# A change to a kernel

A Trainium2 kernel in Tile for eight cores. Each change is traced through the code before it is run; then its result is given, and at the end why.

## The inputs

From the reference program:

~~~python
kernel_name = 'mk_adj_ffn_d1_adj_r2_ceec9e'
~~~

The reference program's inputs, by name, type and shape, before any split over the cores:

~~~text
x: bfloat16 [8192, 128]
adj: bfloat16 [8192, 8192]
L0_gnn_W: bfloat16 [128, 128]
L0_gnn_B: bfloat16 [128]
L0_ffn_gate_w: bfloat16 [128, 16]
L0_ffn_gate_b: bfloat16 [16]
L0_ffn_w1: bfloat16 [16, 128, 256]
L0_ffn_b1: bfloat16 [16, 256]
L0_ffn_w2: bfloat16 [16, 256, 128]
L0_ffn_b2: bfloat16 [16, 128]
L0_ffn_gamma: bfloat16 [128]
L0_ffn_beta: bfloat16 [128]
~~~

## The kernel

This version passes the check below. Parts that the changes do not touch are left out, as marked.

~~~python
import math
from contextlib import ExitStack
import numpy as np
import concourse.bass as bass
from concourse import mybir
BF = mybir.dt.bfloat16
F16 = mybir.dt.float16
F32 = mybir.dt.float32
I16 = mybir.dt.int16
U16 = mybir.dt.uint16
U32 = mybir.dt.uint32
A = mybir.AluOpType
AF = mybir.ActivationFunctionType
N = 8192
D = 128
E = 16
F = 256
ROWS = [384, 384, 256]
BASE = [sum(ROWS[:b]) for b in range(len(ROWS))]
NB = len(ROWS)
CJ = {512: 8, 384: 8, 256: 8, 128: 16}
SUB = 1
EPS = 1e-5
S = 4096.0
KREC = 32500.0
SQ2 = math.sqrt(2.0)
RSQ_BATCHES = [[(0, 0), (0, 1), (0, 2), (0, 3)], [(1, 0), (1, 1), (1, 2)], [(2, 0), (2, 1), (2, 2)]]
RSQ_OF = {k: i for i, group in enumerate(RSQ_BATCHES) for k in group}
class Plan:
    LAG = 0.12
    def __init__(self, slots):
        self.ops, self.free = {}, dict(slots)
    def add(self, name, engines, deps, prio, emit, take=(), give=(), table=None, after=0.0):
        assert name not in self.ops, name
        self.ops[name] = dict(name=name, engines=dict(engines), deps=list(deps), prio=prio, emit=emit,
                              take=list(take), give=list(give), table=table, after=after)
    def run(self):
        done, idle, table = {}, {}, None
        order, free, returns = [], dict(self.free), []
        waiting = dict(self.ops)
        for o in waiting.values():
            for e in o["engines"]:
                idle[e] = 0.0
            assert all(d in self.ops for d in o["deps"]), (o["name"], o["deps"])
        now = 0.0
        while waiting:
            for r in [r for r in returns if r[0] <= now]:
                returns.remove(r)
                free[r[1]] += 1
            started = True
            while started:
                started = False
                for e in idle:
                    if idle[e] > now:
                        continue
                    best = None
                    for o in waiting.values():
                        if e not in o["engines"] or o["after"] > now:
                            continue
                        if any(d not in done or done[d] + self.LAG > now for d in o["deps"]):
                            continue
                        if any(free[t] < o["take"].count(t) for t in o["take"]):
                            continue
                        dur = o["engines"][e]
                        if any(max(idle[f], now) + o["engines"][f] < now + dur for f in o["engines"] if f != e):
                            continue
                        key = (o["prio"], o["name"])
                        if o["table"] not in (None, table) and table is not None:
                            key = (o["prio"] + 12, o["name"])
                        if best is None or key < best[0]:
                            best = (key, o, dur)
                    if best is None:
                        continue
                    _, o, dur = best
                    if o["table"] is not None:
                        dur += 1.3 * (o["table"] != table)
                        table = o["table"]
                    end = now + dur
                    idle[e] = end
                    done[o["name"]] = end
                    for t in o["take"]:
                        free[t] -= 1
                    returns += [(end + self.LAG, t) for t in o["give"]]
                    order.append((now, o, e))
                    del waiting[o["name"]]
                    started = True
            times = [t for t in idle.values() if t > now] + [t + self.LAG for t in done.values() if t + self.LAG > now]
            times += [r[0] for r in returns if r[0] > now] + [o["after"] for o in waiting.values() if o["after"] > now]
            if waiting:
                assert times, ("stuck", [o["name"] for o in waiting.values()][:20], free)
                now = min(times)
        return order
def input_shard_spec():
    return {"adj": (("core_a", "core_b", "hbm"), None)}
def kernel(tc, ins, outs):
    nc = tc.nc
    out = outs[0]
# ... lines 98 to 112 left out
    sel_d = nc.inline_tensor(sel_np.reshape(E, E * D), name="sel_d")
    iota_d = nc.inline_tensor(iota_np, name="iota_d")
    ident_d = nc.inline_tensor(np.eye(D, dtype=np.float32), name="ident_d")
    gt_d = [nc.dram_tensor(f"gt_d{b}", [E, ROWS[b]], F16) for b in range(NB)]
    with ExitStack() as ctx:
        cp = ctx.enter_context(tc.sbuf_pool(name="consts", bufs=1))
        rp = ctx.enter_context(tc.sbuf_pool(name="rp", bufs=6))
        ep = ctx.enter_context(tc.sbuf_pool(name="ep", bufs=3))
        wp = ctx.enter_context(tc.sbuf_pool(name="wp", bufs=8))
        fp = ctx.enter_context(tc.sbuf_pool(name="fp", bufs=2))
        hp_ = ctx.enter_context(tc.sbuf_pool(name="hp_", bufs=3))
        sp = ctx.enter_context(tc.sbuf_pool(name="sp", bufs=3))
        pag = ctx.enter_context(tc.psum_pool(name="pag", bufs=1))
        pst = ctx.enter_context(tc.psum_pool(name="pst", bufs=2))
        ph = ctx.enter_context(tc.psum_pool(name="ph", bufs=4))
        po = ctx.enter_context(tc.psum_pool(name="po", bufs=1))
        def cj(b):
            return CJ[ROWS[b]]
        def load_chunk(b, c):
            r = rp.tile([128, cj(b), ROWS[b]], BF, name="r")
            w = cj(b) * 128
            nc.sync.dma_start_transpose(
                out=r[:], in_=adj[BASE[b]:BASE[b] + ROWS[b], c * w:(c + 1) * w])
            return r
        lctx = ExitStack()
        lnp = lctx.enter_context(tc.sbuf_pool(name="lnp", bufs=1))
        rtiles = {}
        w1 = lnp.tile([D, E, F], BF, name="w1")
        xT = lnp.tile([128, N], BF, name="xT")
        w2 = cp.tile([128, E, 2, D], BF, name="w2")
        xown = cp.tile([128, 8, D], BF, name="xown")
        cmat = cp.tile([D, D], BF, name="cmat")
        nc.gpsimd.dma_start(out=cmat[:], in_=cmat_d[:, :])
        dmat = cp.tile([D, D], BF, name="dmat")
        nc.gpsimd.dma_start(out=dmat[:], in_=dmat_d[:, :])
        e127 = cp.tile([1, D], BF, name="e127")
        nc.gpsimd.dma_start(out=e127[:], in_=e127_d[:, :])
        W = cp.tile([D, D], BF, name="W")
        nc.scalar.dma_start(out=W[:], in_=ins["L0_gnn_W"][:, :])
        gw = cp.tile([D, E], BF, name="gw")
        nc.scalar.dma_start(out=gw[:], in_=ins["L0_ffn_gate_w"][:, :])
        brow = cp.tile([1, D], BF, name="brow")
        nc.scalar.dma_start(out=brow[:], in_=ins["L0_gnn_B"][:].unsqueeze(0))
        gbb = cp.tile([128, E], F32, name="gbb")
        nc.gpsimd.dma_start(out=gbb[:], in_=ins["L0_ffn_gate_b"][:].partition_broadcast(128))
        iota = cp.tile([D, E], U32, name="iota")
        nc.scalar.dma_start(out=iota[:], in_=iota_d[:, :])
        ident = cp.tile([D, D], F32, name="ident")
        nc.scalar.dma_start(out=ident[:], in_=ident_d[:, :])
        b1 = cp.tile([E, F], F16, name="b1")
        nc.gpsimd.dma_start(out=b1[:], in_=ins["L0_ffn_b1"][:, :])
        sel = cp.tile([E, E, D], F16, name="sel")
        nc.gpsimd.dma_start(out=sel[:], in_=sel_d[:, :].rearrange("k (e m) -> k e m", e=E))
        b2 = cp.tile([E, D], F16, name="b2")
        nc.gpsimd.dma_start(out=b2[:], in_=ins["L0_ffn_b2"][:, :])
        gam = cp.tile([128, D], F32, name="gam")
        nc.gpsimd.dma_start(out=gam[:], in_=ins["L0_ffn_gamma"][:].partition_broadcast(128))
        bet = cp.tile([128, D], F32, name="bet")
        nc.gpsimd.dma_start(out=bet[:], in_=ins["L0_ffn_beta"][:].partition_broadcast(128))
        def const(shape, v, dt, name):
            t = cp.tile(shape, dt, name=name)
            nc.gpsimd.memset(t[:], v)
            return t
        col = const([128, 1], 1.0 / D, BF, "col")
        epsb = const([128, 1], EPS, F32, "epsb")
        tiny = const([128, 1], 1e-6 / S, F32, "tiny")
        mhalf = const([128, 4], -0.5, F32, "mhalf")
        ee = const([128, 4], math.e, F32, "ee")
        zero = const([128, 1], 0.0, F32, "zero")
        offb = const([128, 1], SQ2 * 8.0 / S, F32, "offb")
        warmup = const([128, 1], 1.0, F32, "warmup")
        nc.scalar.activation(out=warmup[:], in_=warmup[:], func=AF.Abs_reciprocal_sqrt, bias=epsb[:])
        gbp = None
        env = {}
        plan = Plan(dict(r=6, x0=3, w=8, agg=1, st=2, h=4, o=1, xg=2, hs=3, sq=2, xrs=1, fin=1, ln=1))
        DVE, ACT, POOL, PE, SP = "DVE", "ACT", "POOL", "PE", "SP"
        VE = {DVE: nc.vector, POOL: nc.gpsimd}
        def tt2(n):
            return n / 1920 + 0.08
        def ts4(n):
            return n / 3840 + 0.08
        def p1(n):
            return n / 960 + 0.07
        def act(n):
            return n / 1200 + 0.1
        def pool(n):
            return n / 1150 + 0.1
        def mm(n, k=1):
            return k * (n / 2400 * 1.35 + 0.02)
        chunks = [(b, c) for b in range(NB) for c in range(64 // cj(b))]
        index = {k: i for i, k in enumerate(chunks)}
        def add_chunk(b, c):
            k, g = (b, c), 10 * index[(b, c)]
            shape = [128, cj(b), ROWS[b]]
            n = cj(b) * ROWS[b]
            def ld(e):
                env["r", k] = load_chunk(b, c)
            plan.add(("r", k), {SP: n / 1130 + 0.1}, [], g - 200, ld, take=["r"], after=0.0)
            rd = plan_delay(("r", k), 2.0)
            if k in RSQ_OF:
                def rsq(e):
                    env["w", k] = wp.tile(shape, F16, name="w")
                    nc.scalar.activation(out=env["w", k][:], in_=env["r", k][:], func=AF.Abs_reciprocal_sqrt, scale=1.0 / S, bias=tiny[:])
                def uu(e):
                    nc.vector.tensor_tensor(out=env["r", k][:].bitcast(I16), in0=env["w", k][:], in1=env["w", k][:], op=A.mult)
                group = RSQ_BATCHES[RSQ_OF[k]]
                lead = 10 * index[group[0]]
                plan.add(("rsq", k), {ACT: act(n)}, [rd], lead - 60 + index[k] * 0.01, rsq, take=["w"], table=15)
                plan.add(("u", k), {DVE: tt2(n)}, [("rsq", k)], g + 1, uu)
                off, bias = S + 8.0, offb
            else:
                def x0(e):
                    env["x0", k] = ep.tile(shape, BF, name="x0")
                    nc.gpsimd.tensor_scalar(out=env["x0", k][:].bitcast(U16), in0=env["r", k][:].bitcast(U16), scalar1=-1.0, scalar2=KREC, op0=A.mult, op1=A.add)
                def t1(e):
                    nc.vector.tensor_tensor(out=env["r", k][:].bitcast(F16), in0=env["r", k][:], in1=env["x0", k][:], op=A.mult)
                def t2(e):
                    t = env["r", k][:].bitcast(F16)
                    VE[e].tensor_scalar(out=t, in0=t, scalar1=-S, scalar2=2.0017 * S, op0=A.mult, op1=A.add)
                def t3(e):
                    r = env["r", k][:]
                    nc.vector.tensor_tensor(out=r.bitcast(I16), in0=env["x0", k][:], in1=r.bitcast(F16), op=A.mult)
                plan.add(("x0", k), {POOL: pool(n)}, [rd], g, x0, take=["x0"])
                plan.add(("t1", k), {DVE: tt2(n)}, [("x0", k)], g + 1, t1)
                plan.add(("t2", k), {DVE: ts4(n)}, [("t1", k)], g + 1, t2)
                plan.add(("u", k), {DVE: tt2(n)}, [("t2", k)], g + 1, t3, give=["x0"])
                off, bias = S, zero
            def v(e):
                u = env["r", k][:].bitcast(I16)
                VE[e].tensor_scalar(out=u, in0=u, scalar1=1.0, scalar2=-off, op0=A.mult, op1=A.add)
            def derf(e):
                if k not in RSQ_OF:
                    env["w", k] = wp.tile(shape, F16, name="w")
                nc.scalar.activation(out=env["w", k][:], in_=env["r", k][:].bitcast(U16), func=AF.Derivative_Erf, scale=SQ2 / S, bias=bias[:])
            def mms(e):
                if c == 0:
                    env["agg", b] = pag.tile([128, ROWS[b]], F32, name="agg")
                if k == chunks[-1]:
                    nc.gpsimd.tensor_copy(out=mine1[:, W1COLS:W1COLS + 1], in_=env["w", k][:, 0, 0:1])
                for i in range(cj(b)):
                    jt = c * cj(b) + i
                    nc.tensor.matmul(out=env["agg", b][:], lhsT=env["y"][:, jt, :], rhs=env["w", k][:, i, :], start=(jt == 0), stop=(jt == 63))
            plan.add(("v", k), {DVE: ts4(n), POOL: pool(n)}, [("u", k)], g + 1, v)
            plan.add(("derf", k), {ACT: act(n)}, [("v", k)], g + 2, derf, take=[] if k in RSQ_OF else ["w"], give=["r"], table=17)
            prev = [("mm", chunks[index[k] - 1])] if c else []
            ys = [("yev", t) for t in range(c * cj(b) // 4, (c + 1) * cj(b) // 4)] if b == 0 else [("yev", 15)]
            plan.add(("mm", k), {PE: mm(ROWS[b], cj(b))}, [("derf", k)] + prev + ys, g + 3, mms,
                     take=["agg"] if c == 0 else [], give=["w"])
        def plan_delay(name, d):
            plan.add(("lag", name), {("lag", name): d}, [name], 0, lambda e: None)
            return ("lag", name)
        def add_ln1():
            def ldx(e):
                nc.sync.dma_start_transpose(out=xT[:], in_=x[:, :])
            plan.add("xT", {SP: 7.2}, [("r", chunks[3])], -190, ldx)
            rd = plan_delay("xT", 2.0)
            env["y"] = cp.tile([128, 64, D], F16, name="y")
            env["rstd"] = cp.tile([128, 64], F32, name="rstd")
            def cps(t):
                def f(e):
                    if t == 0:
                        env["mps"] = pst.tile([128, 64], F32, name="mps", tag="st")
                    env["cps", t] = ph.tile([128, 512], F32, name="cps", tag="h")
                    nc.tensor.matmul(out=env["cps", t][:], lhsT=cmat[:], rhs=xT[:, t * 512:(t + 1) * 512], start=True, stop=True)
                return f
            def sq(t):
                def f(e):
                    env["sq", t] = sp.tile([128, 512], BF, name="sq", bufs=2)
                    nc.scalar.activation(out=env["sq", t][:], in_=env["cps", t][:], func=AF.Square)
                return f
            def var(t):
                def f(e):
                    for k in range(4):
                        nc.tensor.matmul(out=env["mps"][:, t * 4 + k:t * 4 + k + 1], lhsT=env["sq", t][:, k * 128:(k + 1) * 128], rhs=col[:], start=True, stop=True)
                return f
            for t in range(16):
                plan.add(("cps", t), {PE: 0.43}, [rd], -100 + t, cps(t), take=["h"] + (["st"] if t == 0 else []))
                plan.add(("sq", t), {ACT: 0.48}, [("cps", t)], -90, sq(t), take=["sq"], give=["h"])
                plan.add(("var", t), {PE: 0.3}, [("sq", t)], -95, var(t), give=["sq"])
            def rstd(e):
                nc.scalar.activation(out=env["rstd"][:], in_=env["mps"][:], func=AF.Abs_reciprocal_sqrt, bias=epsb[:])
            plan.add("rstd", {ACT: 0.2}, [("var", t) for t in range(16)], -80, rstd, give=["st"], table=15)
            def yps(t):
                def f(e):
                    env["yps", t] = ph.tile([128, 4, D], F32, name="yps", tag="h")
                    for k in range(4):
                        nc.tensor.matmul(out=env["yps", t][:, k, :], lhsT=xT[:, (t * 4 + k) * 128:(t * 4 + k + 1) * 128], rhs=cmat[:], start=True, stop=True)
                return f
            def yev(t):
                def f(e):
                    y, ps, rs = env["y"], env["yps", t], env["rstd"]
                    if e == ACT:
                        for k in range(4):
                            nc.scalar.activation(out=y[:, t * 4 + k, :], in_=ps[:, k, :], func=AF.Copy, scale=rs[:, t * 4 + k:t * 4 + k + 1])
                    else:
                        nc.vector.tensor_tensor(out=y[:, t * 4:t * 4 + 4, :], in0=ps[:], in1=rs[:, t * 4:t * 4 + 4].unsqueeze(2).to_broadcast([128, 4, D]), op=A.mult)
                    nc.gpsimd.memset(y[:, t * 4:t * 4 + 4, D - 1:D], 1.0)
                return f
            for t in range(16):
                plan.add(("yps", t), {PE: 0.4}, [rd] + [("cps", 15)], -70 + t, yps(t), take=["h"])
                plan.add(("yev", t), {DVE: 0.61, ACT: 1.1}, [("yps", t), "rstd"], -60 + 4 * t, yev(t), give=["h"])
        def add_fold():
            def ldw1(e):
                nc.sync.dma_start(out=w1[:], in_=ins["L0_ffn_w1"][:, :, :].rearrange("e d f -> d e f"))
            def ldxo(e):
                for b in range(NB):
                    ns = ROWS[b] // 128
                    nc.sync.dma_start(
                        out=xown[:, BASE[b] // 128:BASE[b] // 128 + ns, :],
                        in_=x[bass.ds(pid * 1024 + BASE[b], ROWS[b]), :].rearrange("(p s) d -> p s d", s=ns))
            def ldw2(e):
                nc.sync.dma_start(out=w2[:], in_=ins["L0_ffn_w2"][:, :, :].rearrange("e (f g) h -> f e g h", g=2))
            plan.add("w1", {SP: 3.2}, [("r", chunks[6])], -200, ldw1)
            plan.add("xo", {SP: 1.2}, ["w1"], -200, ldxo)
            plan.add("w2", {SP: 3.2}, [("r", chunks[7])], -200, ldw2)
            w1d, xod, w2d = plan_delay("w1", 2.0), plan_delay("xo", 2.0), plan_delay("w2", 2.0)
            env["Wc"] = cp.tile([D, D], F32, name="Wc")
            env["gwc"] = cp.tile([D, E], F32, name="gwc")
            env["w1c"] = cp.tile([D, E, 2, 128], F16, name="w1c")
            def wps(e):
                env["wps"] = po.tile([D, D], F32, name="wps", tag="o")
                nc.tensor.matmul(out=env["wps"][:], lhsT=dmat[:], rhs=W[:], start=True, stop=False)
                nc.tensor.matmul(out=env["wps"][:], lhsT=e127[:], rhs=brow[:], start=False, stop=True)
            def wev(e):
                nc.scalar.activation(out=env["Wc"][:], in_=env["wps"][:], func=AF.Copy, scale=math.sqrt(math.pi) / 2)
            def gps(e):
                env["gps"] = po.tile([D, E], F32, name="gps", tag="o")
                nc.tensor.matmul(out=env["gps"][:], lhsT=cmat[:], rhs=gw[:], start=True, stop=True)
            def gev(e):
                nc.vector.tensor_copy(out=env["gwc"][:], in_=env["gps"][:])
            plan.add("wps", {PE: 0.3}, [], 0, wps, take=["o"], after=9.0)
            plan.add("wev", {ACT: 0.2}, ["wps"], 0, wev, give=["o"])
            plan.add("gps", {PE: 0.3}, ["wev"], 0, gps, take=["o"])
            plan.add("gev", {DVE: 0.1}, ["gps"], 0, gev, give=["o"])
            def b1s(e):
                nc.gpsimd.tensor_scalar(out=b1[:], in0=b1[:], scalar1=1.0 / D, scalar2=0.0, op0=A.mult, op1=A.add)
            plan.add("b1s", {POOL: 0.4}, [], 0, b1s, after=6.0)
            def p1f(k):
                def f(e):
                    env["p1", k] = ph.tile([D, 2, F], F32, name="p1", tag="h")
                    for j in range(2):
                        nc.tensor.matmul(out=env["p1", k][:, j, :], lhsT=cmat[:], rhs=w1[:, 2 * k + j, :], start=True, stop=False)
                        nc.tensor.matmul(out=env["p1", k][:, j, :], lhsT=sel[:, 2 * k + j, :], rhs=b1[:], start=False, stop=True)
                return f
            def p1e(k):
                def f(e):
                    o, i = env["w1c"][:, 2 * k:2 * k + 2, :, :], env["p1", k][:].rearrange("d e (p g) -> d e g p", g=2)
                    if e == ACT:
                        nc.scalar.activation(out=o, in_=i, func=AF.Copy)
                    else:
                        nc.vector.tensor_copy(out=o, in_=i)
                return f
            for k in range(E // 2):
                plan.add(("p1", k), {PE: 0.8}, [w1d, "b1s"], 60 + k, p1f(k), take=["h"])
                plan.add(("p1e", k), {ACT: 0.48, DVE: 0.61}, [("p1", k)], 60 + k, p1e(k), give=["h"])
            def fold_end(e):
                nonlocal gbp
                lctx.close()
                gbp = ctx.enter_context(tc.sbuf_pool(name="gbp", bufs=1))
            plan.add("folded", {"none": 0.01}, [("p1e", k) for k in range(E // 2)] + [("yev", t) for t in range(16)], 0, fold_end)
            return xod, w2d
        W1COLS = BASE[NB - 1]
        mine1 = cp.tile([128, W1COLS + 2], BF, name="mine1")
        mine2 = cp.tile([128, 1024 - W1COLS], BF, name="mine2")
        nc.gpsimd.memset(mine1[:, W1COLS + 1:], 0.0)
        def add_ffn(b, xod, w2d):
            last = b == NB - 1
            R = ROWS[b]
            ns = R // 128
            s0 = BASE[b] // 128
            p0 = 10 * (index[(b, 0)] + 64 // cj(b))
            pc = p0 - 60
            pl = p0 + (70 if b == 0 else 100)
            if last:
                pc, pl = p0 - 60, p0 + 150
            T = {}
            def al(key, shape, dt, bufs=None, pool=sp):
                T[key] = pool.tile(shape, dt, name=key) if bufs is None else pool.tile(shape, dt, name=key, bufs=bufs)
                return T[key]
            def st(name, engines, deps, emit, pr=0.0, take=(), give=()):
                plan.add((name, b), engines, [d if not (isinstance(d, str) and (d, b) in plan.ops) else (d, b) for d in deps], pr, emit, take=take, give=give)
            def f_aggs(e):
                o = al("aggs", [128, R], F32, bufs=1)
                if e == ACT:
                    nc.scalar.activation(out=o[:], in_=env["agg", b][:], func=AF.Copy)
                else:
                    nc.vector.tensor_copy(out=o[:], in_=env["agg", b][:])
            st("aggs", {ACT: act(R), DVE: p1(R)}, [("mm", chunks[index[(b, 0)] + 64 // cj(b) - 1])], f_aggs, pc, give=["agg"])
            def f_x1p(e):
                T["x1p"] = pst.tile([128, ns, D], F32, name="x1p", tag="st")
                for s in range(ns):
                    nc.tensor.matmul(out=T["x1p"][:, s, :], lhsT=T["aggs"][:, s::ns], rhs=env["Wc"][:], start=True, stop=True)
            st("x1p", {PE: 0.3 * ns}, ["aggs", "wev"], f_x1p, pc, take=["st"])
            def f_x1(e):
                al("x1", [128, ns, D], F32)
                nc.vector.tensor_tensor(out=T["x1"][:], in0=T["x1p"][:], in1=xown[:, s0:s0 + ns, :], op=A.add)
            st("x1", {DVE: p1(R)}, ["x1p", xod], f_x1, pc, give=["st"])
            def f_xr(e):
                T["xr"] = pst.tile([128, ns, 128], F32, name="xr", tag="st")
                for s in range(ns):
                    nc.tensor.transpose(out=T["xr"][:, s, :], in_=T["x1"][:, s, :], identity=ident[:])
            st("xr", {PE: 0.25 * ns}, ["x1"], f_xr, pc, take=["st"])
            def f_xrs(e):
                al("xrs", [128, ns, 128], F32, bufs=1)
                if e == ACT:
                    nc.scalar.activation(out=T["xrs"][:], in_=T["xr"][:], func=AF.Copy)
                else:
                    nc.vector.tensor_copy(out=T["xrs"][:], in_=T["xr"][:])
            st("xrs", {ACT: act(R), DVE: p1(R)}, ["xr"], f_xrs, pc, take=["xrs"], give=["st"])
            def f_lg(e):
                T["lg"] = pst.tile([128, ns, E], F32, name="lg", tag="st")
                for s in range(ns):
                    nc.tensor.matmul(out=T["lg"][:, s, :], lhsT=T["xrs"][:, s, :], rhs=env["gwc"][:], start=True, stop=True)
            st("lg", {PE: 0.35 * ns}, ["xrs", "gev"], f_lg, pc, take=["st"], give=["xrs"])
            def stats_ops(src, tag, shift, deps, pr):
                def f_bn(e):
                    a = al(tag + "st", [128, ns, 6], F32)
                    m = al(tag + "mv", [128, ns, 2], F32)
                    for s in range(ns):
                        nc.vector.bn_stats(out=a[:, s, :], in_=T[src][:, s, :])
                    for s in range(ns):
                        nc.vector.bn_aggr(out=m[:, s, :], in_=a[:, s, :])
                    rs = al(tag + "rs", [128, ns], F32)
                    nc.vector.tensor_scalar(out=rs[:], in0=m[:, :, 1], scalar1=EPS, scalar2=None, op0=A.add)
                def f_pow(e):
                    nc.gpsimd.tensor_tensor(out=T[tag + "rs"][:], in0=T[tag + "rs"][:], in1=mhalf[:, 0:ns], op=A.pow)
                def f_nm(e):
                    nm = al(tag + "nm", [128, ns], F32)
                    VE[e].tensor_tensor(out=nm[:], in0=T[tag + "mv"][:, :, 0], in1=T[tag + "rs"][:], op=A.mult)
                    VE[e].tensor_scalar(out=nm[:], in0=nm[:], scalar1=-1.0, scalar2=shift, op0=A.mult, op1=A.add)
                st(tag + "bn", {DVE: 0.28 * ns + 0.3}, deps, f_bn, pr)
                st(tag + "pow", {POOL: 0.3 + 0.2 * ns}, [tag + "bn"], f_pow, pr)
                st(tag + "nm", {DVE: 0.3, POOL: 0.35}, [tag + "pow"], f_nm, pr)
            stats_ops("x1", "a", 1.0, ["x1"], pc)
            def f_h2(s):
                def f(e):
                    if s == 0:
                        al("h2", [128, ns, D], F32)
                    VE[e].tensor_scalar(out=T["h2"][:, s, :], in0=T["x1"][:, s, :], scalar1=T["ars"][:, s:s + 1], scalar2=T["anm"][:, s:s + 1], op0=A.mult, op1=A.add)
                return f
            for s in range(ns):
                st("h2%d" % s, {DVE: 0.26, POOL: 0.43}, ["anm"] + (["h20"] if s else []), f_h2(s), pc + 1)
            def f_top(e):
                lgs = al("lgs", [128, ns, E], F32)
                m8 = al("m8", [128, ns, 8], F32)
                for s in range(ns):
                    nc.vector.scalar_tensor_tensor(out=lgs[:, s, :], in0=T["lg"][:, s, :], scalar=T["ars"][:, s:s + 1], in1=gbb[:], op0=A.mult, op1=A.add)
                for s in range(ns):
                    nc.vector.max(out=m8[:, s, :], in_=lgs[:, s, :])
                pe = al("pe", [128, ns], F32)
                nc.vector.tensor_tensor(out=pe[:], in0=m8[:, :, 1], in1=m8[:, :, 0], op=A.subtract)
            def f_idx(e):
                i8 = al("i8", [128, ns, 8], U32)
                for s in range(ns):
                    nc.vector.max_index(out=i8[:, s, :], in_max=T["m8"][:, s, :], in_values=T["lgs"][:, s, :])
                oh = al("oh", [128, ns, 2, E], F32)
                nc.vector.tensor_tensor(out=oh[:], in0=iota[:].unsqueeze(1).unsqueeze(1).to_broadcast([128, ns, 2, E]),
                                        in1=i8[:, :, 0:2].unsqueeze(3).to_broadcast([128, ns, 2, E]), op=A.is_equal)
            def f_pp(e):
                nc.gpsimd.tensor_tensor(out=T["pe"][:], in0=ee[:, 0:ns], in1=T["pe"][:], op=A.pow)
            def f_G(e):
                G = al("G", [128, ns, E], F32)
                for s in range(ns):
                    nc.vector.scalar_tensor_tensor(out=G[:, s, :], in0=T["oh"][:, s, 1, :], scalar=T["pe"][:, s:s + 1], in1=T["oh"][:, s, 0, :], op0=A.mult, op1=A.add)
            def f_gT(e):
                T["gT"] = pst.tile([E, ns, 128], F32, name="gT", tag="st")
                for s in range(ns):
                    nc.tensor.transpose(out=T["gT"][:, s, :], in_=T["G"][:, s, :], identity=ident[:])
            def f_GT(e):
                GT = al("GT", [E, R], F16)
                i = T["gT"][:].rearrange("e s q -> e (s q)")
                if e == ACT:
                    nc.scalar.activation(out=GT[:], in_=i, func=AF.Copy)
                else:
                    nc.vector.tensor_copy(out=GT[:], in_=i)
            def f_inv(e):
                inv = al("inv", [128, ns], F32)
                nc.vector.tensor_scalar(out=inv[:], in0=T["pe"][:], scalar1=1.0, scalar2=None, op0=A.add)
                nc.vector.reciprocal(out=inv[:], in_=inv[:])
# ... lines 492 to 498 left out
            def f_hT(e):
                T["hT"] = pst.tile([128, ns, 128], F32, name="hT", tag="st")
                for s in range(ns):
                    nc.tensor.transpose(out=T["hT"][:, s, :], in_=T["h2"][:, s, :], identity=ident[:])
            def f_hTh(e):
                hTh = al("hTh", [128, R], F16)
                i = T["hT"][:].rearrange("p s q -> p (s q)")
                if e == ACT:
                    nc.scalar.activation(out=hTh[:], in_=i, func=AF.Copy)
                else:
                    nc.vector.tensor_copy(out=hTh[:], in_=i)
            st("hT", {PE: 0.25 * ns}, ["h2%d" % s for s in range(ns)], f_hT, pc + 2, take=["st"])
            st("hTh", {ACT: act(R), DVE: p1(R)}, ["hT"], f_hTh, pc + 2, give=["st"])
            def f_x1b(e):
                VE[e].tensor_tensor(out=T["x1"][:], in0=T["x1"][:], in1=bet[:].unsqueeze(1).to_broadcast([128, ns, D]), op=A.add)
            st("x1b", {POOL: R * 2.4 / 960 + 0.1}, ["xr"] + ["h2%d" % s for s in range(ns)], f_x1b, pl)
            if last:
                def f_warm(e):
                    T["warm"] = ph.tile([128, 512], F32, name="warm", tag="h")
                    for _ in range(8):
                        nc.tensor.matmul(out=T["warm"][:], lhsT=cmat[:], rhs=w2[:, 0:2], start=True, stop=True)
                st("warm", {PE: 3.0}, ["lg"], f_warm, pc, take=["h"], give=["h"])
                gready = "GT"
            else:
                def f_gd(e):
                    nc.sync.dma_start(out=gt_d[b][:, :], in_=T["GT"][:])
                def f_GB(e):
                    T["GB"] = gbp.tile([128, E, R], F16, name="GB")
                    nc.sync.dma_start(out=T["GB"][:], in_=gt_d[b][:, :].rearrange("e r -> (e r)").partition_broadcast(128).rearrange("p (e r) -> p e r", e=E))
# ... lines 528 to 530 left out
            FB = 512 // R if R <= 256 else 1
            def f_ob(e):
                T["ops"] = po.tile([D, R], F32, name="ops", tag="o")
                nc.tensor.matmul(out=T["ops"][:], lhsT=b2[:], rhs=T["GT"][:], start=True, stop=False)
            st("ob", {PE: mm(R)}, ["GT"], f_ob, pl - 1, take=["o"])
            def f_gb(g):
                def f(e):
                    T["gb", g] = ph.tile([128, 2, R], F32, name="gb", tag="h")
                    for k in range(2):
                        nc.tensor.matmul(out=T["gb", g][:, k, :], lhsT=sel[:, 2 * g + k, :], rhs=T["GT"][:], start=True, stop=True)
                return f
            def f_xg(g):
                def f(e):
                    T["xg", g] = fp.tile([128, 2, R], F16, name="xg")
                    i = T["gb", g][:] if last else T["GB"][:, 2 * g:2 * g + 2, :]
                    nc.vector.tensor_tensor(out=T["xg", g][:], in0=i, in1=T["hTh"][:].unsqueeze(1).to_broadcast([128, 2, R]), op=A.mult)
                return f
            def f_hp(x_, f0):
                def f(e):
                    hp = T["hp", x_, f0] = ph.tile([128, FB, R], F32, name="hp", tag="h")
                    for j in range(FB):
                        nc.tensor.matmul(out=hp[:, j, :], lhsT=env["w1c"][:, x_, f0 + j, :], rhs=T["xg", x_ // 2][:, x_ % 2, :], start=True, stop=True)
                return f
            def f_re(x_, f0):
                def f(e):
                    h = T["hs", x_, f0] = hp_.tile([128, FB, R], BF, name="h")
                    if e == DVE:
                        nc.vector.tensor_scalar(out=h[:], in0=T["hp", x_, f0][:], scalar1=0.0, scalar2=None, op0=A.max)
                    else:
                        nc.scalar.activation(out=h[:], in_=T["hp", x_, f0][:], func=AF.Relu)
                return f
            def f_mo(x_, f0):
                def f(e):
                    for j in range(FB):
                        nc.tensor.matmul(out=T["ops"][:], lhsT=w2[:, x_, f0 + j, :], rhs=T["hs", x_, f0][:, j, :], start=False, stop=(x_ == E - 1 and f0 + j == 1))
                return f
# ... lines 567 to 578 left out
            def f_osb(e):
                al("osb", [D, R], F32, bufs=1)
                if e == ACT:
                    nc.scalar.activation(out=T["osb"][:], in_=T["ops"][:], func=AF.Copy)
                else:
                    nc.vector.tensor_copy(out=T["osb"][:], in_=T["ops"][:])
            def f_mo2(e):
                T["mo"] = pst.tile([128, ns, D], F32, name="mo", tag="st")
                for s in range(ns):
                    nc.tensor.transpose(out=T["mo"][:, s, :], in_=T["osb"][:, s * 128:(s + 1) * 128], identity=ident[:])
            def f_yy(e):
                al("yy", [128, ns, D], F32, bufs=1)
                for s in range(ns):
                    nc.vector.scalar_tensor_tensor(out=T["yy"][:, s, :], in0=T["mo"][:, s, :], scalar=T["inv"][:, s:s + 1], in1=T["h2"][:, s, :], op0=A.mult, op1=A.add)
            pf = pl + 33
            st("osb", {ACT: act(R), DVE: p1(R)}, [prev], f_osb, pf, take=["fin"], give=["o"])
            st("mo", {PE: 0.25 * ns}, ["osb"], f_mo2, pf, take=["st"])
            st("yy", {DVE: 0.2 * ns}, ["mo", "inv"], f_yy, pf, give=["st"])
            stats_ops("yy", "b", 0.0, ["yy"], pf)
            def f_z(s):
                def f(e):
                    VE[e].tensor_scalar(out=T["yy"][:, s, :], in0=T["yy"][:, s, :], scalar1=T["brs"][:, s:s + 1], scalar2=T["bnm"][:, s:s + 1], op0=A.mult, op1=A.add)
                return f
            for s in range(ns):
                st("z%d" % s, {DVE: 0.26, POOL: 0.43}, ["bnm"], f_z(s), pf)
            def f_ga(e):
                VE[e].tensor_tensor(out=T["yy"][:], in0=T["yy"][:], in1=gam[:].unsqueeze(1).to_broadcast([128, ns, D]), op=A.mult)
            def f_fin(e):
                m, c0 = (mine2, s0 * D - W1COLS) if last else (mine1, s0 * D)
                VE[e].tensor_tensor(out=m[:, c0:c0 + ns * D], in0=T["yy"][:].rearrange("p s d -> p (s d)"), in1=T["x1"][:].rearrange("p s d -> p (s d)"), op=A.add)
            both = {DVE: p1(R), POOL: R * 2.4 / 960 + 0.1}
            st("ga", both, ["z%d" % s for s in range(ns)], f_ga, pf)
            st("fin", both, ["ga", "x1b"], f_fin, pf, give=["fin"])
        def gather(every, mine):
            with tc.collective(replica_groups=[list(range(8))], shared_outs=[every[:]], sems=1) as cc:
                (recv,) = cc.sems
                cc.remote_dma_broadcast_einops(every[:], mine[:], remote_sem=recv, repeat="R p f -> S p R f")
                cc.wait_inc(recv, 16, acquire=[every[:]])
        def store(every, b, c0):
            ns = ROWS[b] // 128
            for rr in range(2):
                eng = nc.sync if rr else nc.scalar
                ov = out[:, :].rearrange("(r q) d -> r q d", r=8)[rr * 4:(rr + 1) * 4, BASE[b]:BASE[b] + ROWS[b], :].rearrange("r (p s) d -> p r (s d)", s=ns)
                eng.dma_start(out=ov, in_=every[:, rr * 4:(rr + 1) * 4, c0:c0 + ns * D])
        def gather1(e):
            env["every1"] = gbp.tile([128, 8, W1COLS + 2], BF, name="every1")
            gather(env["every1"], mine1)
        def stores1(e):
            for b in range(NB - 1):
                store(env["every1"], b, BASE[b])
        for k in chunks:
            add_chunk(*k)
        add_ln1()
        xod, w2d = add_fold()
        for b in range(NB):
            add_ffn(b, xod, w2d)
        plan.add("gather1", {POOL: 5.0}, [("fin", b) for b in range(NB - 1)] + [("mm", chunks[-1]), ("pp", NB - 1)], 5000, gather1)
        plan.add("stores1", {"out": 5.0}, ["gather1"], 5000, stores1)
        ET = mybir.EngineType
        with tc.manual_schedule(engines={ET.Activation, ET.DVE, ET.PE, ET.Pool}):
            _ord = plan.run()
            print("PLAN", [(round(t, 1), o["name"], e) for t, o, e in _ord if o["name"][0] in ("aggs", "GT", "osb", "fin") or o["name"] in ("rstd","gather1")])
            for t, o, e in _ord:
                o["emit"](e)
        every2 = gbp.tile([128, 8, 1024 - W1COLS], BF, name="every2")
        gather(every2, mine2)
        store(every2, NB - 1, 0)
~~~

## The check

Each version is built for the chip and then run in the instruction-level simulator with its race detector on. The run must end, and the outputs must be finite and agree with the reference within bounds. A version can fail by a data race, a semaphore race, a deadlock, NaN or inf, wrong values, a read of memory that it has not written, or a refusal by the build. The simulator fills memory that was never written with NaN and refuses most reads of bytes that still belong to an earlier tile. Tile gives a tile its slot at its first write; tiles of one tag take their slots in the order in which the code first writes them, while other ready work may be reordered; a deadlock over slots is found when the kernel is built. The race detector takes semaphore waits and drains, with what follows from them, as order. Queue order serves between TensorE's matmuls and transposes, except in the row-tile case below; on another engine it does not order a compute instruction's write after an earlier compute instruction's read, whatever the distance. It also counts as data races, when nothing orders them, two engines on one PSUM bank and 32-partition quadrant, reads included; two matmuls from different row tiles of one tiling mode into one bank and quadrant; and two Pool instructions in which different Q7 cores both read or both write the same 16 partitions, the cores being counted from each operand's start partition. A wait on an engine's compute instruction covers its earlier compute instructions. Most reads of SBUF or PSUM bytes last written under another tensor's name are refused, padding included.

## Change 1, to the kernel above

~~~diff
--- before.py
+++ after.py
@@ -1,4 +1,6 @@
+import heapq
 import math
+import random
 from contextlib import ExitStack
 import numpy as np
 import concourse.bass as bass
@@ -24,71 +26,101 @@
 S = 4096.0
 KREC = 32500.0
 SQ2 = math.sqrt(2.0)
-RSQ_BATCHES = [[(0, 0), (0, 1), (0, 2), (0, 3)], [(1, 0), (1, 1), (1, 2)], [(2, 0), (2, 1), (2, 2)]]
+TUNE = dict(xt=3, derf0=1, first=4, batch=[3, 3], start=[0, 0], lead=60, pc=[-60, -60, -60], pl=[70, 100, 150],
+            yev=-60, fold=60, bias=1.0, seed=0, amp=0.0, v=0.0, g1=0, r=6, x0=3, w=8)
+RSQ_BATCHES = ([[(0, c)] for c in range(TUNE["first"])]
+               + [[(b + 1, TUNE["start"][b] + c) for c in range(TUNE["batch"][b])] for b in range(2) if TUNE["batch"][b]])
 RSQ_OF = {k: i for i, group in enumerate(RSQ_BATCHES) for k in group}
 class Plan:
     LAG = 0.12
     def __init__(self, slots):
-        self.ops, self.free = {}, dict(slots)
-    def add(self, name, engines, deps, prio, emit, take=(), give=(), table=None, after=0.0):
+        self.ops, self.free, self.rng = {}, dict(slots), random.Random(TUNE["seed"])
+    def add(self, name, engines, deps, prio, emit, take=(), give=(), table=None, after=0.0, batch=None):
         assert name not in self.ops, name
-        self.ops[name] = dict(name=name, engines=dict(engines), deps=list(deps), prio=prio, emit=emit,
-                              take=list(take), give=list(give), table=table, after=after)
+        self.ops[name] = dict(name=name, engines=dict(engines), deps=list(deps), prio=prio, emit=emit, take=list(take),
+                              give=list(give), table=table, after=after, batch=batch, key=(prio + TUNE["amp"] * self.rng.random(), len(self.ops)))
     def run(self):
-        done, idle, table = {}, {}, None
-        order, free, returns = [], dict(self.free), []
-        waiting = dict(self.ops)
-        for o in waiting.values():
+        order, free, table, now = [], dict(self.free), None, 0.0
+        unmet = {n: len(set(o["deps"])) for n, o in self.ops.items()}
+        users = {n: [] for n in self.ops}
+        idle, ready, left = {}, {}, {}
+        events = [(0.0, 0, "go", None)]
+        count = 1
+        def post(t, kind, what):
+            nonlocal count
+            heapq.heappush(events, (t, count, kind, what))
+            count += 1
+        for n, o in self.ops.items():
+            for d in set(o["deps"]):
+                users[d].append(n)
             for e in o["engines"]:
-                idle[e] = 0.0
-            assert all(d in self.ops for d in o["deps"]), (o["name"], o["deps"])
-        now = 0.0
-        while waiting:
-            for r in [r for r in returns if r[0] <= now]:
-                returns.remove(r)
-                free[r[1]] += 1
+                idle.setdefault(e, 0.0)
+                ready.setdefault(e, {})
+            if o["batch"] is not None:
+                left.setdefault(o["batch"], set()).add(n)
+            if not unmet[n]:
+                post(o["after"], "ready", n)
+        current = None
+        todo = len(self.ops)
+        while todo:
+            assert events, ("stuck", now, [n for e in ready for n in ready[e]][:20], free)
+            now = events[0][0]
+            while events and events[0][0] <= now:
+                _, _, kind, what = heapq.heappop(events)
+                if kind == "ready":
+                    for e in self.ops[what]["engines"]:
+                        ready[e][what] = self.ops[what]
+                elif kind == "slot":
+                    free[what] += 1
             started = True
             while started:
                 started = False
                 for e in idle:
-                    if idle[e] > now:
+                    if idle[e] > now or not ready[e]:
                         continue
-                    best = None
-                    for o in waiting.values():
-                        if e not in o["engines"] or o["after"] > now:
-                            continue
-                        if any(d not in done or done[d] + self.LAG > now for d in o["deps"]):
-                            continue
+                    for o in sorted(ready[e].values(), key=lambda o: o["key"]):
                         if any(free[t] < o["take"].count(t) for t in o["take"]):
                             continue
-                        dur = o["engines"][e]
-                        if any(max(idle[f], now) + o["engines"][f] < now + dur for f in o["engines"] if f != e):
+                        dur, other = o["engines"][e], None
+                        if len(o["engines"]) > 1:
+                            for f, alt in o["engines"].items():
+                                if f != e:
+                                    queue = sum(p["engines"][f] for p in ready[f].values() if p["key"] < o["key"])
+                                    if max(idle[f], now) + TUNE["bias"] * queue + alt < now + dur:
+                                        other = f
+                        if other is not None:
                             continue
-                        key = (o["prio"], o["name"])
-                        if o["table"] not in (None, table) and table is not None:
-                            key = (o["prio"] + 12, o["name"])
-                        if best is None or key < best[0]:
-                            best = (key, o, dur)
-                    if best is None:
+                        if o["batch"] is not None and current != o["batch"]:
+                            group = left[o["batch"]]
+                            if current is not None or any(n not in ready[e] for n in group) or free["w"] < len(group):
+                                continue
+                        if o["table"] == 17 and current is not None:
+                            continue
+                        break
+                    else:
                         continue
-                    _, o, dur = best
+                    if o["batch"] is not None:
+                        left[o["batch"]].discard(o["name"])
+                        current = o["batch"] if left[o["batch"]] else None
                     if o["table"] is not None:
                         dur += 1.3 * (o["table"] != table)
                         table = o["table"]
                     end = now + dur
                     idle[e] = end
-                    done[o["name"]] = end
+                    order.append((now, o, e))
+                    todo -= 1
+                    for f in o["engines"]:
+                        del ready[f][o["name"]]
                     for t in o["take"]:
                         free[t] -= 1
-                    returns += [(end + self.LAG, t) for t in o["give"]]
-                    order.append((now, o, e))
-                    del waiting[o["name"]]
+                    post(end, "go", None)
+                    for t in o["give"]:
+                        post(end + self.LAG, "slot", t)
+                    for n in users[o["name"]]:
+                        unmet[n] -= 1
+                        if not unmet[n]:
+                            post(max(end + self.LAG, self.ops[n]["after"]), "ready", n)
                     started = True
-            times = [t for t in idle.values() if t > now] + [t + self.LAG for t in done.values() if t + self.LAG > now]
-            times += [r[0] for r in returns if r[0] > now] + [o["after"] for o in waiting.values() if o["after"] > now]
-            if waiting:
-                assert times, ("stuck", [o["name"] for o in waiting.values()][:20], free)
-                now = min(times)
         return order
 def input_shard_spec():
     return {"adj": (("core_a", "core_b", "hbm"), None)}
@@ -116,9 +148,9 @@
     gt_d = [nc.dram_tensor(f"gt_d{b}", [E, ROWS[b]], F16) for b in range(NB)]
     with ExitStack() as ctx:
         cp = ctx.enter_context(tc.sbuf_pool(name="consts", bufs=1))
-        rp = ctx.enter_context(tc.sbuf_pool(name="rp", bufs=6))
-        ep = ctx.enter_context(tc.sbuf_pool(name="ep", bufs=3))
-        wp = ctx.enter_context(tc.sbuf_pool(name="wp", bufs=8))
+        rp = ctx.enter_context(tc.sbuf_pool(name="rp", bufs=TUNE["r"]))
+        ep = ctx.enter_context(tc.sbuf_pool(name="ep", bufs=TUNE["x0"]))
+        wp = ctx.enter_context(tc.sbuf_pool(name="wp", bufs=TUNE["w"]))
         fp = ctx.enter_context(tc.sbuf_pool(name="fp", bufs=2))
         hp_ = ctx.enter_context(tc.sbuf_pool(name="hp_", bufs=3))
         sp = ctx.enter_context(tc.sbuf_pool(name="sp", bufs=3))
@@ -184,7 +216,7 @@
         nc.scalar.activation(out=warmup[:], in_=warmup[:], func=AF.Abs_reciprocal_sqrt, bias=epsb[:])
         gbp = None
         env = {}
-        plan = Plan(dict(r=6, x0=3, w=8, agg=1, st=2, h=4, o=1, xg=2, hs=3, sq=2, xrs=1, fin=1, ln=1))
+        plan = Plan(dict(r=TUNE["r"], x0=TUNE["x0"], w=TUNE["w"], agg=1, st=2, h=4, o=1, xg=2, hs=3, sq=4, xrs=1, fin=1, ln=1))
         DVE, ACT, POOL, PE, SP = "DVE", "ACT", "POOL", "PE", "SP"
         VE = {DVE: nc.vector, POOL: nc.gpsimd}
         def tt2(n):
@@ -198,7 +230,7 @@
         def pool(n):
             return n / 1150 + 0.1
         def mm(n, k=1):
-            return k * (n / 2400 * 1.35 + 0.02)
+            return k * n / 2000
         chunks = [(b, c) for b in range(NB) for c in range(64 // cj(b))]
         index = {k: i for i, k in enumerate(chunks)}
         def add_chunk(b, c):
@@ -217,7 +249,7 @@
                     nc.vector.tensor_tensor(out=env["r", k][:].bitcast(I16), in0=env["w", k][:], in1=env["w", k][:], op=A.mult)
                 group = RSQ_BATCHES[RSQ_OF[k]]
                 lead = 10 * index[group[0]]
-                plan.add(("rsq", k), {ACT: act(n)}, [rd], lead - 60 + index[k] * 0.01, rsq, take=["w"], table=15)
+                plan.add(("rsq", k), {ACT: act(n)}, [rd], lead - TUNE["lead"] + index[k] * 0.01, rsq, take=["w"], table=15, batch=RSQ_OF[k])
                 plan.add(("u", k), {DVE: tt2(n)}, [("rsq", k)], g + 1, uu)
                 off, bias = S + 8.0, offb
             else:
@@ -252,8 +284,8 @@
                 for i in range(cj(b)):
                     jt = c * cj(b) + i
                     nc.tensor.matmul(out=env["agg", b][:], lhsT=env["y"][:, jt, :], rhs=env["w", k][:, i, :], start=(jt == 0), stop=(jt == 63))
-            plan.add(("v", k), {DVE: ts4(n), POOL: pool(n)}, [("u", k)], g + 1, v)
-            plan.add(("derf", k), {ACT: act(n)}, [("v", k)], g + 2, derf, take=[] if k in RSQ_OF else ["w"], give=["r"], table=17)
+            plan.add(("v", k), {DVE: ts4(n), POOL: pool(n)}, [("u", k)], g + 1 + TUNE["v"], v)
+            plan.add(("derf", k), {ACT: act(n)}, [("v", k)] + (["rstd"] if b == 0 and c < TUNE["derf0"] else []), g + 2, derf, take=[] if k in RSQ_OF else ["w"], give=["r"], table=17)
             prev = [("mm", chunks[index[k] - 1])] if c else []
             ys = [("yev", t) for t in range(c * cj(b) // 4, (c + 1) * cj(b) // 4)] if b == 0 else [("yev", 15)]
             plan.add(("mm", k), {PE: mm(ROWS[b], cj(b))}, [("derf", k)] + prev + ys, g + 3, mms,
@@ -264,7 +296,7 @@
         def add_ln1():
             def ldx(e):
                 nc.sync.dma_start_transpose(out=xT[:], in_=x[:, :])
-            plan.add("xT", {SP: 7.2}, [("r", chunks[3])], -190, ldx)
+            plan.add("xT", {SP: 7.2}, [("r", chunks[TUNE["xt"]])], -1000, ldx)
             rd = plan_delay("xT", 2.0)
             env["y"] = cp.tile([128, 64, D], F16, name="y")
             env["rstd"] = cp.tile([128, 64], F32, name="rstd")
@@ -277,7 +309,7 @@
                 return f
             def sq(t):
                 def f(e):
-                    env["sq", t] = sp.tile([128, 512], BF, name="sq", bufs=2)
+                    env["sq", t] = sp.tile([128, 512], BF, name="sq", bufs=4)
                     nc.scalar.activation(out=env["sq", t][:], in_=env["cps", t][:], func=AF.Square)
                 return f
             def var(t):
@@ -288,7 +320,7 @@
             for t in range(16):
                 plan.add(("cps", t), {PE: 0.43}, [rd], -100 + t, cps(t), take=["h"] + (["st"] if t == 0 else []))
                 plan.add(("sq", t), {ACT: 0.48}, [("cps", t)], -90, sq(t), take=["sq"], give=["h"])
-                plan.add(("var", t), {PE: 0.3}, [("sq", t)], -95, var(t), give=["sq"])
+                plan.add(("var", t), {PE: 0.15}, [("sq", t)], -105, var(t), give=["sq"])
             def rstd(e):
                 nc.scalar.activation(out=env["rstd"][:], in_=env["mps"][:], func=AF.Abs_reciprocal_sqrt, bias=epsb[:])
             plan.add("rstd", {ACT: 0.2}, [("var", t) for t in range(16)], -80, rstd, give=["st"], table=15)
@@ -310,7 +342,7 @@
                 return f
             for t in range(16):
                 plan.add(("yps", t), {PE: 0.4}, [rd] + [("cps", 15)], -70 + t, yps(t), take=["h"])
-                plan.add(("yev", t), {DVE: 0.61, ACT: 1.1}, [("yps", t), "rstd"], -60 + 4 * t, yev(t), give=["h"])
+                plan.add(("yev", t), {DVE: 0.61, ACT: 1.1}, [("yps", t), "rstd"], TUNE["yev"] + 4 * t, yev(t), give=["h"])
         def add_fold():
             def ldw1(e):
                 nc.sync.dma_start(out=w1[:], in_=ins["L0_ffn_w1"][:, :, :].rearrange("e d f -> d e f"))
@@ -363,8 +395,8 @@
                         nc.vector.tensor_copy(out=o, in_=i)
                 return f
             for k in range(E // 2):
-                plan.add(("p1", k), {PE: 0.8}, [w1d, "b1s"], 60 + k, p1f(k), take=["h"])
-                plan.add(("p1e", k), {ACT: 0.48, DVE: 0.61}, [("p1", k)], 60 + k, p1e(k), give=["h"])
+                plan.add(("p1", k), {PE: 0.8}, [w1d, "b1s"], TUNE["fold"] + k, p1f(k), take=["h"])
+                plan.add(("p1e", k), {ACT: 0.48, DVE: 0.61}, [("p1", k)], TUNE["fold"] + k, p1e(k), give=["h"])
             def fold_end(e):
                 nonlocal gbp
                 lctx.close()
@@ -381,10 +413,8 @@
             ns = R // 128
             s0 = BASE[b] // 128
             p0 = 10 * (index[(b, 0)] + 64 // cj(b))
-            pc = p0 - 60
-            pl = p0 + (70 if b == 0 else 100)
-            if last:
-                pc, pl = p0 - 60, p0 + 150
+            pc = p0 + TUNE["pc"][b]
+            pl = p0 + TUNE["pl"][b]
             T = {}
             def al(key, shape, dt, bufs=None, pool=sp):
                 T[key] = pool.tile(shape, dt, name=key) if bufs is None else pool.tile(shape, dt, name=key, bufs=bufs)
@@ -636,9 +666,7 @@
         plan.add("stores1", {"out": 5.0}, ["gather1"], 5000, stores1)
         ET = mybir.EngineType
         with tc.manual_schedule(engines={ET.Activation, ET.DVE, ET.PE, ET.Pool}):
-            _ord = plan.run()
-            print("PLAN", [(round(t, 1), o["name"], e) for t, o, e in _ord if o["name"][0] in ("aggs", "GT", "osb", "fin") or o["name"] in ("rstd","gather1")])
-            for t, o, e in _ord:
+            for t, o, e in plan.run():
                 o["emit"](e)
         every2 = gbp.tile([128, 8, 1024 - W1COLS], BF, name="every2")
         gather(every2, mine2)
~~~

### Trace

1. The hunks in order.
   - The imports gain `heapq` and `random`.
   - `TUNE` is added, and `RSQ_BATCHES` is built from it. `Plan` becomes event-driven, with `batch` groups.
   - Pools `rp`, `ep`, `wp` and plan slots r, x0, w read `TUNE`. Plan slot `sq` goes 2 → 4.
   - `mm` becomes `k * n / 2000`.
   - `rsq` gets `batch=RSQ_OF[k]`; `derf` of (0,0) gains dependency `"rstd"`; `v` gains a zero offset.
   - `xT` priority goes to -1000. The tile `sq` gets `bufs=4`. `var` has a new cost and priority.
   - `yev`, `p1`, `p1e`, `pc` and `pl` read `TUNE`.
   - The `PLAN` print goes.

2. `RSQ_BATCHES` by hand: `first=4` gives [(0,0)], [(0,1)], [(0,2)], [(0,3)]. `batch=[3,3]`, `start=[0,0]` gives (1,0..2) and (2,0..2). The member set is the old one, so `off`/`bias` and the `take` of `derf` are the same per chunk. Pool counts are 6, 3 and 8, as before. `pc` is -60 for all, and `pl` is 70, 100, 150, also as before.

3. Can the planner lose a dependency? `unmet[n] = len(set(o["deps"]))`, `users` is filled from the same set, and a user becomes ready only at `end + self.LAG`. A slot returns at `end + self.LAG`. An op with two engines is placed in both `ready` maps, and both entries are deleted on start. Each op is emitted once, after its producers. Tile derives semaphores from the emitted accesses, so a changed order that still emits each op after its producers, and keeps conflicting accesses in their old order, does not remove a wait that they need.

4. Can two engines each decline the same op for ever? An idle engine e declines when `max(idle[f], now) + queue + alt < now + dur`. With both idle this needs queue_f + alt_f < alt_e and queue_e + alt_e < alt_f, which contradict each other. If f is busy, a "go" event is posted at its end. This closes.

5. Can a batch starve on w? Group (1,0..2) needs `free["w"] >= 3` and all three members ready. While it waits, its chunks hold three of six r slots. Loads go in index order. Chunks (1,3) to (1,7) can each take one w, at most five, and release r; then (2,0..2) hold the other three r slots. (2,3) cannot load, so no sixth later `derf` takes a w. After batch 0's matmuls drain, 8 - 5 = 3 w remain, exactly enough. Group (2,0..2) has a later key. `current` returns to None after the last member, and members are all ready with their w counted before the first starts. No stuck state is visible.

6. Does the new `rstd` edge on `derf` (0,0) form a cycle? `rstd` needs the sixteen `var`, these need `sq` on ACT, and these need `cps`, which needs `xT` after load (0,3). Four loads fit six r slots without any `derf`. The four `rsq` take four of eight w. No path from `derf` (0,0) leads to `rstd`. `cps` uses four h slots, returned by `sq`; `yps` waits for `("cps", 15)`. The chain ends.

7. Slots against counts for `sq`: the plan says 4, and the tile says `bufs=4`. The reader `var` gives the slot back and Tile orders reuse. A plan count equal to the pool count is consistent.

8. Is there room for the two extra `sq` slots? Each is 512 × 2 = 1024 bytes per partition, +2048. The totals, with tiles padded to 32 bytes per partition:
   - cp: w2 8192, xown 2048, cmat/dmat/e127/W/brow/b2 1536, gw/gbb/iota 160, ident/b1/gam/bet 2048, sel 4096, eight small constants 256, y 16384, rstd 256, Wc 512, gwc 64, w1c 8192, mine1 1540 → 1568, mine2 512. Sum 45824.
   - rp 6 × 6144 = 36864; ep 18432; wp 49152. Sum 104448.
   - fp 2 × 1536 = 3072; hp_ 3 × 1024 = 3072.
   - sp: aggs, xrs, osb, yy 4 × 1536 = 6144; x1 and h2 9216; the two stats sets 1152; lgs 576; m8 288; pe 96; inv 96; i8 288; oh 1152; G 576; GT 2304; hTh 2304. Sum 24192, plus `sq`: 2048 before, 4096 after.
   - `lnp` is 16384 + 8192 = 24576 and closes in `fold_end`; then `gbp` opens on top: GB 12288, every1 8 × 770 × 2 = 12320, every2 4096. Sum 28704, the larger of the two.

9. Adding up before the change: 45824 + 104448 + 6144 + 24192 + 2048 + 28704 = 211360. After: 213408. The Trainium skill's SBUF page puts the trn2 budget at 224 KiB active less 16 KiB of descriptor scratch, about 208 KiB = 212992. The old kernel fits with 1632 bytes spare; the new one is 416 bytes over.

10. Can the total be smaller? `sp` stays open beneath `gbp`, and its tag `sq` keeps its slots until the pool closes with `ctx`; nothing closes it after the layer norm. GB, every1 and every2 have different tags in one pool, so they do not share bytes. Without the 32-byte padding the sum would drop by about 780 bytes and just fit; the padding rule stands for SBUF tiles. The omitted ranges lie before the pools and among the plan entries; any tile there would only add.

11. Remaining places: `mm`, `var` and the `TUNE` priorities alter only order. PSUM stays at pag 1 + pst 2 + ph 4 + po 1 = 8 banks. No operand changes dtype or engine. The values computed are those of the earlier version.

12. Weighing: the planner, the slot counts and the new `rstd` edge close. The one finding is the SBUF total, pushed past 212992 by `bufs=4` on `sq`; it would be met at build when `gbp` is placed, before any run. The margin of 416 bytes rests on the padding, so some doubt stays. The forecast is a refusal by the build for lack of space.

Verdict before the run: the build refuses it (chance of passing: 39 in 100).

### Result

The version was refused by the build.

~~~text
ValueError: Not enough space for pool "gbp" with 28.03125 kb per partition, max_allocated=0 in MemoryType.SB. There was 27.46875 kb per partition left
Pool allocated at kernel.py:485
~~~

## Trying a fix

Steps 8 to 10 found this: pool "gbp" needs 28.03125 kb (28704 bytes), and 27.46875 kb is left, so 576 bytes are missing, not 416. The tile `sq` with `bufs=4` in `sp` added 2048. In `lnp` its bytes end with `lctx.close()`.

~~~diff
--- before.py
+++ after.py
@@ -310,5 +310,5 @@
             def sq(t):
                 def f(e):
-                    env["sq", t] = sp.tile([128, 512], BF, name="sq", bufs=4)
+                    env["sq", t] = lnp.tile([128, 512], BF, name="sq", bufs=4)
                     nc.scalar.activation(out=env["sq", t][:], in_=env["cps", t][:], func=AF.Square)
                 return f
~~~

The pools under `gbp` shrink by 4096 bytes, leaving 31.46875 kb; `lnp` grows to 28672 bytes and fits too. All `var` precede `rstd`, every `yev` and "folded", so no `sq` is used after the close. The four slots stay. New is that `every2` may lie over `sq`, as `every1` already lies over `xT`. The larger doubt is a race or slot fault in the new order that the space error hid. Chance of passing: 77 in 100.

The patched version passed the check.

The pass confirms that the space was the fault: the patched version builds and runs in the simulator, with no hidden race or slot fault found by the check, and it was not run on a chip. The patch cures the fault for the check. It gives up nothing of the change, since `sq` keeps its four slots, and adds no wait in the code; the printed lines show no second place to mend.

## Why change 1 failed

The rule is the build's: a pool must find its whole size free when it is placed, beside every pool still open. `sp` is entered in `ctx` and stays open under `gbp`, while `lnp` is closed by `fold_end` first. Before the change `bufs=2` protected these lines: `gbp` had 28128 + 2048 = 30176 bytes for its 28704, 1472 to spare.

On a chip. The build refuses this version, so no program exists and nothing reaches a chip.

The trace in hindsight. The forecast of a refusal by the build was right, by the right cause. Steps 8 to 10 decided it; their size for `gbp` is the message's.

Step 9, "416 bytes over", is false: the shortage is 576 bytes. Its "1632 bytes spare" should be 1472. Step 12 repeats "416 bytes". The visible tiles recount to 184704 bytes outside `gbp`, as the trace had; against 212992 that leaves 28288, and the message shows 160 less, which no printed line explains.

The refusal settles that the total does not fit, whatever the padding and the left-out lines add to it. The patched version's pass settles, for the simulator, the planner questions of steps 4 to 6.

Step 11, "No operand changes dtype or engine", does not follow: the new rule weighs `TUNE["bias"] * queue`, so an op with two engines, such as `yev` or `v`, may start on the other one. For the same reason its "alter only order" and "The values computed are those of the earlier version" do not follow, as another engine may round differently; that pass covers this too, for the simulator. Step 3 is right that an op is emitted after its producers, but its ready time is `end + self.LAG` of the dependency started last: one started earlier that ends later may still run in the plan.

To carry over. When a change adds buffers to a tag, add up in bytes, at each point where a pool is placed, every pool open then, and check whether the grown pool is still one of them; here 2048 bytes in a pool that stays open were 576 too many.
